# A change to a kernel

A Trainium2 kernel in raw Bass. Each change is traced through the code before it is run; then its result is given, and at the end why.

## The inputs

From the reference program:

~~~python
kernel_name = 'mk_vit_tower_cls_d1_tok_img1024_r4_c936fc'
~~~

The reference program's inputs, by name, type and shape:

~~~text
x: float32 [16, 3, 112, 112]
cls_tok: float32 [1, 1, 256]
L0_tok_W: float32 [256, 768]
L0_tok_b: float32 [256]
L0_attn_Wqkv: float32 [768, 256]
L0_attn_bqkv: float32 [768]
L0_attn_Wo: float32 [256, 256]
L0_attn_bo: float32 [256]
L0_ffn_w1: float32 [1024, 256]
L0_ffn_b1: float32 [1024]
L0_ffn_w2: float32 [256, 1024]
L0_ffn_b2: float32 [256]
~~~

## The kernel

This version passes the check below. Parts that the changes do not touch are left out, as marked.

~~~python
from contextlib import ExitStack
import concourse.bass as bass
from concourse import mybir
ALU = mybir.AluOpType
ACT = mybir.ActivationFunctionType
AX_X = mybir.AxisListType.X
F32 = mybir.dt.float32
F32R = mybir.dt.float32r
F16 = mybir.dt.float16
F8 = mybir.dt.float8e4
P = 128
IMAGES, TOKENS, D = 16, 50, 256
PATCHES = TOKENS - 1
TILE = 2 * TOKENS
TILES = IMAGES * TOKENS // TILE
PATCH_DIM = 768
KP = PATCH_DIM // P
KD = D // P
HEADS, HD = 16, 16
CHUNK = 3 * HD
QKV = HEADS * CHUNK
QUADS, QTOK = 4, 25
ROWS = QTOK * HEADS
QH = ROWS // TOKENS
SLOT = 64
IDLE_N = 256
LEAD = SLOT - TOKENS
USED = SLOT + TOKENS
CENTRED = 2
EXACT = 3
AHEAD = 5
FF = 4 * D
KF = FF // P
EPS = 1e-5
SCALE = float(HD) ** -0.5
CHUNKS = [[(0, 2), (2, 4), (4, 6)], [(0, 2), (2, 4), (4, 6)], [(0, 2), (2, 4), (4, 6)]]
PB = [(0, 2), (2, 5), (5, 8)]
FB = [(0, 2), (2, 4), (4, 7)]
SETS = [(0, 100), (100, 200), (200, 320), (320, 440), (440, 560), (560, 680), (680, 800)]
ENDS = [(b - 1) // TILE for a, b in SETS]
EXACT_FF = 0
def batch_of(batches, t):
    return [n for n, (a, b) in enumerate(batches) if a <= t < b][0]
def columns_of(b):
    return (PB[b][1] - PB[b][0]) * P
def cols_of(b):
    return (PB[b][1] - PB[b][0]) * 2 * PATCHES
def set_ending(t):
    return ENDS.index(t) if t in ENDS else None
def sets_before(t):
    return sum(e < t for e in ENDS)
def size(d):
    return SETS[d][1] - SETS[d][0]
def set_columns(a, b):
    return SETS[a][0], SETS[b - 1][1]
def moves(t):
    found = []
    for j in range(QUADS):
        first = t * TILE + j * QTOK
        for d, (a, b) in enumerate(SETS):
            z, e = max(a, first), min(b, first + QTOK)
            if z < e:
                found.append((32 * j + z - first, e - z, d, z - a))
    return found
def moved(d):
    return sum(m[2] == d for t in range(TILES) for m in moves(t))
def piece(b, c):
    return slice(*CHUNKS[b][c])
def build(nc, xt0, xt1, xt2, wt, wqkvt, wqkv_rows, wot, w1t, w2t, columns, bqkv_rows, bo_rows, b2_rows, identity, wmean_row, v_rows, out):
    xt = [xt0, xt1, xt2]
    with ExitStack() as ctx:
        def sb(name, shape, dt=F32):
            return ctx.enter_context(nc.sbuf_tensor(name, shape, dt))
        def sem(name):
            return ctx.enter_context(nc.semaphore(name))
        def halves(name, shape):
            return sb(name + "_hi", shape, F32R), sb(name + "_lo", shape, F32R)
        x0_sb = sb("x0_sb", [P, KP, cols_of(0)])
# ... lines 79 to 83 left out
        w1_sb = sb("w1_sb", [P, KD, FF])
# ... lines 85 to 88 left out
        w1_h = halves("w1", [P, KD, FF])
        w2_q = sb("w2_q", [P, KF, D], F8)
# ... lines 91 to 105 left out
        hfc0 = sb("hfc0", [P, KD, columns_of(0)])
        hf_h = [None, halves("hf1", [P, KD, columns_of(1)]), halves("hf2", [P, KD, columns_of(2)])]
        h0 = sb("h0", [P, 2, D])
        h0_bo = sb("h0_bo", [P, TILES, D])
        h1 = sb("h1", [P, len(SETS), D])
        stats = sb("stats", [P, 2, 2, 6])
        mv = sb("mv", [P, 2, 2, 2])
# ... lines 113 to 119 left out
        v_sb = sb("v_sb", [P, 2, 16, 32])
        shifted = sb("shifted", [P, 2, QH // 2, 2 * TOKENS])
        probs = sb("probs", [P, 2, QH // 2, P])
        probsT = sb("probsT", [P, 2, QH, TOKENS])
        att = sb("att", [P, 2, HEADS, 32])
        rsum = sb("rsum", [P, 2, HEADS])
        rmax = sb("rmax", [P, 2, QH])
        vals = sb("vals", [P, 2, HEADS, HD])
        valsT = sb("valsT", [P, KD, TILES * TILE])
        xn2T = sb("xn2T", [P, KD, set_columns(*FB[EXACT_FF])[1]])
        xn2T_h = halves("xn2T", [P, KD, TILES * TILE - set_columns(*FB[EXACT_FF])[1]])
        hq = sb("hq", [P, KF, TILES * TILE], F8)
        out_sb = x1_sb[:, :, :].rearrange("p k n -> p (k n)")[:, 0:4 * D].rearrange("p (s d) -> p s d", s=4)
        ff16 = x2_sb[:, 0, 0:D].bitcast(F16).rearrange("p (s d) -> p s d", s=2)
        psum = ctx.enter_context(nc.psum_tensor("psum", [P, 8, 512], F32))
        p_scores = psum[:, 0:2, :].rearrange("p b (g s) -> p b g s", s=SLOT)
        p_slots = psum[:, 0:2, :].rearrange("p b (g s) -> p (b g) s", s=SLOT)
        p_probsT = psum[:, 2:4, :]
        p_turn2 = psum[:, 3, 0:KD * P]
        p_att = psum[:, 4, :]
        p_wide = psum[:, 5:7, :]
        p_valsT = psum[:, 7, 0:KD * P]
        def patch_bank(b, m):
            return ((5, 6), (4, 7), (6, 5))[b][m]
        def p_h0(t):
            return psum[:, (2, 3, 3)[t] if t < 3 else 2, 0:D]
        p_mean = psum[:, 7, 0:columns_of(0)]
        def quads(x, t, k):
            b = batch_of(PB, t)
            return x[b][:, k, P * (t - PB[b][0]):P * (t - PB[b][0] + 1)]
        x_in = [[sem(f"x{b}_in{c}") for c in range(len(CHUNKS[b]))] for b in range(3)]
        w_in = [sem(f"w_in{c}") for c in range(len(CHUNKS[0]))]
        wqkv_in = [sem(f"wqkv_in{k}") for k in range(KD)]
        wo_in = sem("wo_in")
        w1_in = sem("w1_in")
        w2_in = sem("w2_in")
        ident_in = sem("ident_in")
# ... lines 157 to 192 left out
        kT_done = sem("kT_done")
        max_done = sem("max_done")
        shifted_done = sem("shifted_done")
        att_turned = sem("att_turned")
        rsum_done = sem("rsum_done")
        valsT_done = sem("valsT_done")
        h1_done = sem("h1_done")
        stats2_done = sem("stats2_done")
        mv2_done = sem("mv2_done")
        xn2T_done = sem("xn2T_done")
        xn2T_lo_done = sem("xn2T_lo_done")
        ff16_done = sem("ff16_done")
        wqkv_hi_done = sem("wqkv_hi_done")
        w1_hi_done = sem("w1_hi_done")
        w2q_done = sem("w2q_done")
        hf_done = sem("hf_done")
        h0_done = sem("h0_done")
        probs_done = sem("probs_done")
        probsT_done = sem("probsT_done")
        xn2_done = sem("xn2_done")
        xn2T_hi_done = sem("xn2T_hi_done")
        hq_done = sem("hq_done")
        pool_init = sem("pool_init")
# ... lines 216 to 220 left out
        h0bo_done = sem("h0bo_done")
        h0_in = [sem(f"h0_in{d}") for d in range(len(SETS))]
        vals_done = sem("vals_done")
        eps2_done = sem("eps2_done")
        rstd2_done = sem("rstd2_done")
        shift2_done = sem("shift2_done")
        out_done = sem("out_done")
        last_done = sem("last_done")
        ff1_order = [(f, m) for f in range(len(FB)) for m in range(KF)]
        ff1_at = {4: [0], 5: [2], 6: [4], 7: [6, 7, 8, 9]}
        ff1_mid = {4: [1], 5: [3], 6: [5]}
        ff1_bank = [(n + 1) % 2 for n in range(KF * len(FB))]
        def xn2T_out(d):
            n = FB[EXACT_FF][1]
            return (xn2T_done, d + 1) if d < n else (xn2T_lo_done, d - n + 1)
        def half_columns(a, b):
            a0 = set_columns(*FB[EXACT_FF])[1]
            return slice(set_columns(a, b)[0] - a0, set_columns(a, b)[1] - a0)
        def turned2(d):
            return p_turn2.rearrange("p (k n) -> p k n", k=KD)[:, :, 0:size(d)]
        def ff1_drained(n):
            same = [p for p in range(n) if ff1_bank[p] == ff1_bank[n]]
            return same[-1] + 1 if same else 0
        def v_keys(s, j):
            rows = v_rows[s, 32 * j:32 * j + QTOK].rearrange("n w -> (n w)").rearrange("(u q e) -> q u e", q=TOKENS, e=CHUNK)
            return rows[:, :, 2 * HD:]
        def store_out(queue, d, a, b):
            queue.dma_start(out[SETS[d][0] + a:SETS[d][0] + b, :],
                            out_sb[a:b, d % 4]).then_inc(out_stored[d % 4], 16)
        def all_stored(q):
            return sum(2 if d == len(SETS) - 1 else 1 for d in range(len(SETS)) if d % 4 == q)
        block = ctx.enter_context(nc.Block())
        @block.sync
        def _(sp):
            def load_w(c):
                kc = piece(0, c)
                sp.dma_start(w_sb[:, kc, :], wt[:, kc, :]).then_inc(w_in[c], 16)
            def load_x(b, c):
                kc = piece(b, c)
                sp.dma_start(x_sb[b][:, kc, :], xt[b][:, kc, :]).then_inc(x_in[b][c], 16)
            load_w(0)
            for c in range(1, len(CHUNKS[0])):
                load_w(c)
                load_x(0, c)
            load_x(1, 0)
            for k in range(KD):
                sp.dma_start(wqkv_sb[:, k, :], wqkvt[:, k, :]).then_inc(wqkv_in[k], 16)
            sp.dma_start(wqkv_r[:, :, :], wqkv_rows).then_inc(wqkv_r_in, 16)
            sp.dma_start(bqkv_sb[:, :], bqkv_rows).then_inc(bqkv_in, 16)
            for c in range(1, len(CHUNKS[1])):
                load_x(1, c)
            sp.dma_start(bo_sb[:, :], bo_rows).then_inc(bo_in, 16)
            for c in range(len(CHUNKS[2])):
                load_x(2, c)
            sp.dma_start(wo_sb[:, :, :], wot).then_inc(wo_in, 16)
            sp.dma_start(b2_sb[:, :], b2_rows).then_inc(b2_in, 16)
            def move_tokens(t):
                sp.wait_ge(h0bo_done, t + 1)
                for row, n, d, to in moves(t):
                    sp.dma_start(h1[to:to + n, d], h0_bo[row:row + n, t]).then_inc(h0_in[d], 16)
            sp.wait_ge(pool_init, 4)
            for t in range(TILES):
                s = t % 2
                sp.wait_ge(qkv_done, t + 1)
                if t >= 2:
                    sp.wait_ge(v_in[s], 16 * QUADS * (t // 2))
                sp.dma_start(v_rows[s], qkv_sb[:, s]).then_inc(v_stored, 16)
                sp.wait_ge(v_stored, 16 * (t + 1))
                if t >= 2:
                    sp.wait_ge(pe_att, t - 1)
                for j in range(QUADS):
                    first = LEAD + j // 2 * TOKENS
                    heads = slice(j % 2 * QH, (j % 2 + 1) * QH)
                    sp.dma_start(v_sb[first:first + TOKENS, s, heads, 0:HD], v_keys(s, j)).then_inc(v_in[s], 16)
                if t == 0:
                    sp.dma_start(w1_sb[:, :, :], w1t).then_inc(w1_in, 16)
                elif t == 1:
                    sp.dma_start(w2_sb[:, :, :], w2t).then_inc(w2_in, 16)
                move_tokens(t)
            last = len(SETS) - 1
            for d in range(last):
                sp.wait_ge(out_done, d + 1)
                store_out(sp, d, 0, size(d))
            sp.wait_ge(last_done, 1)
            store_out(sp, last, 0, 64)
            for q in range(4):
                sp.wait_ge(out_stored[q], 16 * all_stored(q))
        @block.tensor
        def _(pe):
            def product(dst, lhsT, rhs, first, last):
                pe.matmul(dst, lhsT[0], rhs[0], start=first, stop=False)
                pe.matmul(dst, lhsT[0], rhs[1], start=False, stop=False)
                return pe.matmul(dst, lhsT[1], rhs[0], start=False, stop=last)
            def keep_busy(n, bank):
                for _ in range(n):
                    pe.matmul(psum[:, bank, 0:IDLE_N].rearrange("p (r n) -> p r n", n=P), idle_in[:, :],
                              idle_in[:, :].unsqueeze(1).to_broadcast([P, IDLE_N // P, P]), start=True, stop=True)
            def patch(b, m, ks):
                n = cols_of(b)
                dst = psum[:, patch_bank(b, m), 0:n]
                for k in ks:
                    c = [a for a, z in CHUNKS[b]].index(k) if k in [a for a, z in CHUNKS[b]] else None
                    if c is not None:
                        pe.wait_ge(x_in[b][c], 16)
                        if b == 0:
                            pe.wait_ge(w_in[c], 16)
                    if k == 0 and b == 1:
                        pe.wait_ge(dve_init, 2)
                        if m == 1:
                            pe.wait_ge(hfc_done, KD)
                    if k == 0 and b == 2:
                        pe.wait_ge(qkv_done, 2 if m == 0 else 4)
                    last = pe.matmul(dst, w_sb[:, k, m * P:(m + 1) * P], x_sb[b][:, k, :],
                                     start=(k == 0), stop=(k == KP - 1))
                    if k == KP - 1:
                        last.then_inc(pe_patch, 1)
            def mean_of_tokens():
                pe.wait_ge(hf_done, KD)
                pe.wait_ge(pool_init, 1)
                for k in range(KD):
                    last = pe.matmul(p_mean, mean_by[:, :], hf[0][:, k, :], start=(k == 0), stop=(k == KD - 1))
                last.then_inc(pe_mean, 1)
            def turn_h0(t):
# ... lines 344 to 347 left out
                elif t == 2:
                    pe.wait_ge(probsT_done, 2)
                elif t <= 4:
                    pe.wait_ge(probsT_done, 3)
                    pe.wait_ge(h0_done, t)
                else:
                    pe.wait_ge(probsT_done, 2 * (t - 3) + 1)
                for k in range(KD):
                    last = pe.transpose(p_h0(t)[:, k * P:(k + 1) * P], quads(hf, t, k), ident)
                last.then_inc(pe_h0, 1)
            def qkv(t, n):
                b = batch_of(PB, t)
                if n == 0:
                    if t < CENTRED:
                        pe.wait_ge(hfc_done, KD)
                        for k in range(KD):
                            pe.wait_ge(wqkv_in[k], 16)
                    elif t < EXACT:
                        pe.wait_ge(hf_done, KD * (b + 1))
                        pe.wait_ge(wqkv_c_done, KD)
                    else:
                        pe.wait_ge(hf_lo_done, KD * b)
                        pe.wait_ge(wqkv_lo_done, KD)
                    if t >= 1:
                        pe.wait_ge(qkv_done, t)
                    if t == 4:
                        pe.wait_ge(hf_done, 3 * KD)
                if t > 4:
                    pieces = ff1_at[t - 1] + ff1_mid.get(t - 2, [])
                    drained = [p + 1 for p in pieces if ff1_bank[p] == n]
                    if drained:
                        pe.wait_ge(hq_done, max(drained))
                if t == 2 and n == 1:
                    pe.wait_ge(hf_done, 2 * KD + 1)
                part = slice(n * QKV // 2, (n + 1) * QKV // 2)
                for k in range(KD):
                    if t < CENTRED:
                        last = pe.matmul(p_wide[:, n, 0:QKV // 2], hfc0[:, k, t * P:(t + 1) * P], wqkv_sb[:, k, part],
                                         start=(k == 0), stop=(k == KD - 1))
                    elif t < EXACT:
                        last = pe.matmul(p_wide[:, n, 0:QKV // 2], quads(hf, t, k), wqkv_c[:, k, part],
                                         start=(k == 0), stop=(k == KD - 1))
                    else:
                        last = product(p_wide[:, n, 0:QKV // 2], [quads([h and h[half] for h in hf_h], t, k) for half in range(2)],
                                       [w[:, k, part] for w in wqkv_h], k == 0, k == KD - 1)
                if n == 1:
                    last.then_inc(pe_qkv, 1)
            def scores(t):
                pe.wait_ge(qT_done, t + 1)
                pe.wait_ge(kT_done, t + 1)
                if t == 0:
                    pe.wait_ge(dve_init, 1)
                else:
                    pe.wait_ge(shifted_done, 2 * t)
                for g in range(QH):
# ... lines 403 to 409 left out
            def turn_probs(t, b):
                pe.wait_ge(probs_done, 2 * t + b + 1)
                if b == 0:
                    if t != 1:
                        pe.wait_ge(h0_done, {0: 1, 2: 5, 3: 6, 4: 7}.get(t, TILES))
                else:
                    if t == 0:
                        pe.wait_ge(h0_done, 2)
                    if t == 1:
                        pe.wait_ge(h0_done, 3)
                    if t >= 3:
                        pe.wait_ge(*xn2T_out(sets_before(t - 2) - 1))
                if t >= 1:
                    pe.wait_ge(probsT_done, 2 * t - 1 + b)
                for i in range(QH // 2):
                    last = pe.transpose(p_probsT[:, b, i * P:i * P + USED], probs[0:USED, b, i, :], ident[0:USED, 0:USED])
                last.then_inc(pe_probsT, 1)
            def attend(t):
                pe.wait_ge(v_in[t % 2], 16 * QUADS * (t // 2 + 1))
                if t == 0:
                    pe.wait_ge(hf_done, KD + 1)
                    pe.wait_ge(pool_init, 4)
                else:
                    pe.wait_ge(att_turned, t)
                for g in range(QH):
                    h, i = g // (QH // 2), g % (QH // 2)
                    if i == 0:
                        pe.wait_ge(probsT_done, 2 * t + h + 1)
                    for a in range(2):
                        for b in range(2):
                            j = 2 * b + a
                            rows = slice(64, 64 + TOKENS) if b else slice(0, 64)
                            last = pe.matmul(p_att[32 * j:32 * j + 32, TOKENS * g:TOKENS * (g + 1)],
                                             v_sb[rows, t % 2, QH * a + g, :],
                                             probsT[rows, h, 2 * i + a, :], start=True, stop=True)
                last.then_inc(pe_att, 1)
            def turn_vals(t):
                pe.wait_ge(vals_done, t + 1)
                if t == 0:
                    pe.wait_ge(hf_done, 2 * KD)
                    pe.wait_ge(pool_init, 4)
                else:
                    pe.wait_ge(valsT_done, t)
                    pe.wait_ge(h1_done, sets_before(t))
                for k in range(KD):
                    heads = vals[:, t % 2, 8 * k:8 * k + 8, :].rearrange("p c d -> p (c d)")
                    last = pe.transpose(p_valsT[:, k * P:(k + 1) * P], heads, ident)
                last.then_inc(pe_valsT, 1)
            def project(d):
                a, b = SETS[d]
                if d == 0:
                    pe.wait_ge(wo_in, 16)
                pe.wait_ge(valsT_done, ENDS[d] + 1)
                for k in range(KD):
                    last = pe.matmul(psum[0:size(d), 7, 0:D], valsT[:, k, a:b], wo_sb[:, k, :],
                                     start=(k == 0), stop=(k == KD - 1))
                last.then_inc(pe_proj, 1)
            def turn2(d):
                n = size(d)
                pe.wait_ge(xn2_done, d + 1)
                pe.wait_ge(probsT_done, 2 * min(TILES, ENDS[d] + 3))
                if d >= 1:
                    pe.wait_ge(*xn2T_out(d - 1))
                for k in range(KD):
                    last = pe.transpose(p_turn2[:, k * P:k * P + n], xn2[0:n, d % 2, k * P:(k + 1) * P], ident[0:n, 0:n])
                last.then_inc(pe_turn2, 1)
            def ff1(n, iteration):
                f, m = ff1_order[n]
                a, b = FB[f]
                if n == 0:
                    pe.wait_ge(w1_in, 16)
                elif n == KF:
                    pe.wait_ge(w1_lo_done, KD)
                pe.wait_ge(*xn2T_out(b - 1))
                pe.wait_ge(qkv_done, min(TILES, iteration + 1))
                if ff1_drained(n):
                    pe.wait_ge(hq_done, ff1_drained(n))
                first, end = set_columns(a, b)
                for k in range(KD):
                    dst = p_wide[:, ff1_bank[n], 0:end - first]
                    if f == EXACT_FF:
                        last = pe.matmul(dst, w1_sb[:, k, m * P:(m + 1) * P], xn2T[:, k],
                                         start=(k == 0), stop=(k == KD - 1))
                    else:
                        last = product(dst, [w[:, k, m * P:(m + 1) * P] for w in w1_h],
                                       [x[:, k, half_columns(a, b)] for x in xn2T_h], k == 0, k == KD - 1)
                last.then_inc(pe_ff1, 1)
            def ff2(d, iteration):
                a, b = SETS[d]
                if d == 0:
                    pe.wait_ge(w2q_done, 2)
                f = batch_of(FB, d)
                if d > FB[f][0]:
                    pe.wait_ge(hq_done, KF * (f + 1))
                pe.wait_ge(shifted_done, min(2 * TILES, 2 * iteration + 2))
                if d >= 2:
                    pe.wait_ge(ff16_done, d - 1)
                for k in range(KF):
                    if d == FB[f][0]:
                        pe.wait_ge(hq_done, KF * f + k + 1)
                    last = pe.matmul(psum[0:size(d), d % 2, 0:D], hq[:, k, a:b], w2_q[:, k, :], start=(k == 0), stop=(k == KF - 1))
                last.then_inc(pe_ff2, 1)
            pe.wait_ge(idle_ready, 1)
            keep_busy(15, 7)
            for c, (a, z) in enumerate(CHUNKS[0]):
                for m in range(KD):
                    patch(0, m, range(a, z))
            patch(1, 0, range(0, 1))
            mean_of_tokens()
            turn_h0(0)
# ... lines 520 to 545 left out
            for i in range(2, TILES):
                scores(i)
                if i + 1 < TILES:
                    for n in ff1_at.get(i, []):
                        ff1(n, i)
                    if 3 <= i <= 5:
                        turn_h0(i + 2)
# ... lines 553 to 556 left out
                    qkv(i + 1, 1)
                else:
                    for n in ff1_at[i][:-1]:
                        ff1(n, i)
                    turn_vals(i - 1)
                    ff1(ff1_at[i][-1], i)
                turn_probs(i, 0)
                turn_probs(i, 1)
                if i == 2:
                    patch(2, 1, range(0, KP // 2))
                    turn_vals(i - 1)
                    patch(2, 1, range(KP // 2, KP))
                if set_ending(i - 1) is not None:
                    project(set_ending(i - 1))
                if i + 1 == TILES:
                    ff2(0, i)
                attend(i)
                for n in ff1_mid.get(i, []):
                    ff1(n, i + 1)
                if i + 2 == AHEAD:
                    qkv(AHEAD, 0)
                if set_ending(i - 2) is not None:
                    turn2(set_ending(i - 2))
            ff1(10, TILES)
            ff1(11, TILES)
            turn_vals(TILES - 1)
            ff1(12, TILES)
            project(6)
            turn2(5)
            for n in range(13, 16):
                ff1(n, TILES)
            ff2(1, TILES)
            turn2(6)
            ff2(2, TILES)
            ff2(3, TILES)
            for n in range(16, 24):
                ff1(n, TILES)
            for d in range(4, 7):
                ff2(d, TILES)
        @block.vector
        def _(dve):
            dve.memset(idle_in[:, :].bitcast(F32), 0.0).then_inc(idle_ready, 1)
            dve.memset(psum[:, 0:2, :].rearrange("p b n -> p (b n)"), 0.0).then_inc(dve_init, 1)
            dve.memset(p_att, 1.0).then_inc(dve_init, 1)
            def low(dst, src, hi):
                return dve.tensor_tensor(dst, src, hi, ALU.subtract)
            def centre(m):
                dve.wait_ge(pe_mean, 1)
                low(hfc0[:, m], hf[0][:, m], p_mean).then_inc(hfc_done, 1)
            def sum_weights():
                dve.wait_ge(wqkv_r_in, 16)
                dve.reduce_sum(wsum[:, :], wqkv_r[:, :, :], AX_X).then_inc(wsum_done, 1)
                dve.wait_ge(wsum_done, 1)
                dve.tensor_scalar(wmean[:, :], wsum[:, :], 1.0 / D, None, ALU.mult).then_inc(wmean_done, 1)
            def embed(m):
                dve.wait_ge(pe_patch, m + 1)
                dve.wait_ge(cols_in, 16)
                dve.wait_ge(pads_done, 1)
                images = hf[0][:, m].rearrange("p (i s) -> p i s", s=2 * 32)
                patches = psum[:, patch_bank(0, m), 0:cols_of(0)].rearrange("p (i s) -> p i s", s=PATCHES)
                by = tok_col[:, m:m + 1]
                dve.tensor_scalar(images[:, :, 1:QTOK], patches[:, :, 0:QTOK - 1], by, None, ALU.add)
                dve.tensor_scalar(images[:, :, 32:32 + QTOK], patches[:, :, QTOK - 1:], by, None,
                                  ALU.add).then_inc(hf_done, 1)
            def measure1(t):
                dve.wait_ge(pe_h0, t + 1)
                dve.wait_ge(h0_done, t + 1)
                dve.bn_stats(stats[:, 0, t % 2], h0[:, t % 2]).then_inc(stats1_done, 1)
            def gather1(t):
                dve.wait_ge(stats1_done, t + 1)
                if t >= 2:
                    dve.wait_ge(rstd1_done, t - 1)
                dve.bn_aggr(mv[:, 0, t % 2], stats[:, 0, t % 2]).then_inc(mv1_done, 1)
            def scale_qkv(t):
                dve.wait_ge(pe_qkv, t + 1)
                dve.wait_ge(rstd1_done, t + 1)
                if t == 0:
                    dve.wait_ge(bqkv_in, 16)
                if t >= 2:
                    dve.wait_ge(kT_done, t - 1)
                    dve.wait_ge(v_stored, 16 * (t - 1))
                dve.scalar_tensor_tensor(qkv_sb[:, t % 2].rearrange("p (n c) -> p n c", n=2),
                                         p_wide[:, :, 0:QKV // 2], rstd[:, 0, t % 2:t % 2 + 1],
                                         bqkv_sb[:, :].rearrange("p (n c) -> p n c", n=2),
                                         ALU.mult, ALU.add).then_inc(qkv_done, 1)
# ... lines 642 to 648 left out
            def turn_k(t):
                if t >= 2:
                    dve.wait_ge(pe_scores, t - 1)
                by_chunk = qkv_sb[:, t % 2].rearrange("p (c e) -> p c e", e=CHUNK)
                dve.transpose(kT[:, t % 2, LEAD:].rearrange("p (n c) -> p c n", c=HEADS),
                              by_chunk[:, :, HD:HD + 32]).then_inc(kT_done, 1)
            def maxima(t):
                dve.wait_ge(pe_scores, t + 1)
                if t >= 1:
                    dve.wait_ge(shifted_done, 2 * t)
                dve.reduce_max(rmax[:, :, :].rearrange("p b g -> p (b g)"), p_slots[:, :, 0:TOKENS],
                               AX_X).then_inc(max_done, 1)
# ... lines 661 to 670 left out
            def turn_att(t):
                dve.wait_ge(pe_att, t + 1)
                if t >= 2:
                    dve.wait_ge(vals_done, t - 1)
                dve.transpose(att[:, t % 2], p_att.rearrange("p (n c) -> p c n", c=HEADS)).then_inc(att_turned, 1)
            def invert(t):
                dve.wait_ge(att_turned, t + 1)
                dve.reciprocal(rsum[:, t % 2], att[:, t % 2, :, HD]).then_inc(rsum_done, 1)
            def add_attention(d):
                n = size(d)
                dve.wait_ge(pe_proj, d + 1)
                dve.wait_ge(h0_in[d], 16 * moved(d))
                dve.tensor_tensor(h1[0:n, d], psum[0:n, 7, 0:D], h1[0:n, d], ALU.add).then_inc(h1_done, 1)
            def measure2(d):
                n = size(d)
                dve.wait_ge(h1_done, d + 1)
                dve.bn_stats(stats[0:n, 1, d % 2], h1[0:n, d]).then_inc(stats2_done, 1)
            def gather2(d):
                n = size(d)
                dve.wait_ge(stats2_done, d + 1)
                if d >= 2:
                    dve.wait_ge(shift2_done, d - 1)
                dve.bn_aggr(mv[0:n, 1, d % 2], stats[0:n, 1, d % 2]).then_inc(mv2_done, 1)
            def low_turned2(d):
                dve.wait_ge(xn2T_hi_done, d - FB[EXACT_FF][1] + 1)
                part = half_columns(d, d + 1)
                low(xn2T_h[1][:, :, part], turned2(d), xn2T_h[0][:, :, part].bitcast(F32)).then_inc(xn2T_lo_done, 1)
            def round_out(d):
                n = size(d)
                dve.wait_ge(pe_ff2, d + 1)
                if d == 0:
                    dve.wait_ge(b2q_done, 1)
                if d >= 2:
                    dve.wait_ge(out_done, d - 1)
                dve.tensor_tensor(ff16[0:n, d % 2], psum[0:n, d % 2, 0:D], b2_q[0:n, :],
                                  ALU.add).then_inc(ff16_done, 1)
            embed(1)
# ... lines 708 to 739 left out
            for i in range(2, TILES):
# ... lines 741 to 744 left out
                    measure1(i + 1)
                    gather1(i + 1)
                maxima(i)
                shift(i, 0)
                shift(i, 1)
                if i == 2:
                    scale_qkv(3)
                    turn_att(1)
                    invert(1)
                if i == 6:
                    low_turned2(2)
                if 3 <= i < TILES - 1:
                    scale_qkv(i + 1)
                if i + 1 < TILES:
                    turn_q(i + 1)
                    turn_k(i + 1)
                if i == 2:
                    measure1(4)
                    gather1(4)
                if set_ending(i - 1) is not None:
                    add_attention(set_ending(i - 1))
                    measure2(set_ending(i - 1))
                    gather2(set_ending(i - 1))
                if i == 6:
                    low_turned2(3)
            turn_att(TILES - 1)
            invert(TILES - 1)
            low_turned2(4)
            round_out(0)
            add_attention(6)
            measure2(6)
            gather2(6)
            low_turned2(5)
            round_out(1)
            low_turned2(6)
            round_out(2)
            round_out(3)
            for d in range(4, 7):
                round_out(d)
            d = len(SETS) - 1
            n = size(d)
            dve.wait_ge(ff16_done, d + 1)
            dve.wait_ge(out_stored[d % 4], 16)
            dve.tensor_tensor(out_sb[0:n, d % 4], ff16[0:n, d % 2], h1[0:n, d], ALU.add).then_inc(last_done, 1)
        @block.scalar
        def _(act):
            def high(dst, src):
                return act.activation(dst, src, ACT.Copy)
            def embed(b, m):
                act.wait_ge(pe_patch, KD * b + m + 1)
                if b == 0 and m == 0:
                    act.wait_ge(cols_in, 16)
                if m == 0:
                    act.wait_ge(pads_done, b + 1)
                images = hf[b][:, m].rearrange("p (i s) -> p i s", s=2 * 32)
                patches = psum[:, patch_bank(b, m), 0:cols_of(b)].rearrange("p (i s) -> p i s", s=PATCHES)
                act.activation(images[:, :, 1:QTOK], patches[:, :, 0:QTOK - 1], ACT.Identity, bias=tok_col[:, m:m + 1])
                act.activation(images[:, :, 32:32 + QTOK], patches[:, :, QTOK - 1:], ACT.Identity,
                               bias=tok_col[:, m:m + 1]).then_inc(hf_done, 1)
            def high_tokens(b):
                first = max(EXACT - PB[b][0], 0) * P
                act.wait_ge(hf_done, KD * (b + 1))
                high(hf_h[b][0][:, :, first:], hf[b][:, :, first:]).then_inc(hf_hi_done, 1)
            def keep_h0(t):
                act.wait_ge(pe_h0, t + 1)
                if t >= 2:
                    act.wait_ge(stats1_done, t - 1)
                    act.wait_ge(h0bo_done, t - 1)
                act.activation(h0[:, t % 2], p_h0(t), ACT.Copy).then_inc(h0_done, 1)
            def normalise2(d):
                n = size(d)
                act.wait_ge(shift2_done, d + 1)
                if d >= 2:
                    act.wait_ge(pe_turn2, d - 1)
                act.activation(xn2[0:n, d % 2], h1[0:n, d], ACT.Identity, scale=rstd[0:n, 1, d % 2:d % 2 + 1],
                               bias=shift_by[0:n, 1, d % 2:d % 2 + 1]).then_inc(xn2_done, 1)
            def exponentials(t, b):
                n = 2 * t + b
                act.wait_ge(shifted_done, n + 1)
                if n >= 2:
                    act.wait_ge(pe_probsT, n - 1)
                act.activation(probs[:, b, :, LEAD:LEAD + 2 * TOKENS], shifted[:, b], ACT.Exp,
                               scale=SCALE).then_inc(probs_done, 1)
            def copy_probs(t, b):
                n = 2 * t + b
                act.wait_ge(pe_probsT, n + 1)
                if t >= 1:
                    act.wait_ge(pe_att, t)
                act.activation(probsT[:, b], p_probsT[:, b, :].rearrange("p (g s) -> p g s", s=SLOT)[:, :, 0:TOKENS],
                               ACT.Copy).then_inc(probsT_done, 1)
            def copy_vals(t):
                act.wait_ge(pe_valsT, t + 1)
                turned = p_valsT.rearrange("p (k j n) -> p k j n", k=KD, n=32)[:, :, :, 0:QTOK]
                act.activation(valsT[:, :, TILE * t:TILE * (t + 1)].rearrange("p k (j n) -> p k j n", j=QUADS), turned,
                               ACT.Copy).then_inc(valsT_done, 1)
            def high_turned2(d):
                act.wait_ge(pe_turn2, d + 1)
                if d < FB[EXACT_FF][1]:
                    act.activation(xn2T[:, :, slice(*SETS[d])], turned2(d), ACT.Copy).then_inc(xn2T_done, 1)
                else:
                    high(xn2T_h[0][:, :, half_columns(d, d + 1)], turned2(d)).then_inc(xn2T_hi_done, 1)
            def relu(n):
                f, m = ff1_order[n]
                a, b = FB[f]
                first, end = set_columns(a, b)
                act.wait_ge(pe_ff1, n + 1)
                act.activation(hq[:, m, first:end], p_wide[:, ff1_bank[n], 0:end - first], ACT.Relu,
                               bias=b1_col[:, m:m + 1], saturate=False).then_inc(hq_done, 1)
            act.dma_start(x_sb[0][:, piece(0, 0), :], xt[0][:, piece(0, 0), :]).then_inc(x_in[0][0], 16)
            act.dma_start(cols[:, :], columns).then_inc(cols_in, 16)
# ... lines 855 to 867 left out
            copy_probs(0, 1)
            for k in range(KD):
                act.wait_ge(wqkv_c_done, k + 1)
                high(wqkv_h[0][:, k], wqkv_c[:, k]).then_inc(wqkv_hi_done, 1)
            high_tokens(1)
            exponentials(1, 0)
            exponentials(1, 1)
            keep_h0(2)
            embed(2, 0)
            copy_probs(1, 0)
            copy_probs(1, 1)
            copy_vals(0)
            keep_h0(3)
            act.wait_ge(b2_in, 16)
            act.activation(b2_q[:, :], b2_sb[:, :], ACT.Copy).then_inc(b2q_done, 1)
            keep_h0(4)
            act.wait_ge(w1_in, 16)
            for k in range(KD):
                high(w1_h[0][:, k], w1_sb[:, k]).then_inc(w1_hi_done, 1)
            for i in range(2, TILES):
                if i == 3:
                    high_tokens(2)
                if i == TILES - 1:
                    for n in ff1_at[i][:-1]:
                        relu(n)
                    copy_vals(i - 1)
                else:
                    for n in ff1_at.get(i, []):
                        relu(n)
                    if 3 <= i <= 5:
                        keep_h0(i + 2)
# ... lines 899 to 902 left out
                if i == TILES - 1:
                    relu(ff1_at[i][-1])
                copy_probs(i, 0)
                copy_probs(i, 1)
                if i == 2:
                    copy_vals(i - 1)
                    embed(2, 1)
                d = set_ending(i - 2)
                if d is not None:
                    normalise2(d)
                for n in ff1_mid.get(i, []):
                    relu(n)
                if d is not None:
                    high_turned2(d)
                if 5 <= i <= 6:
                    part = slice((i - 5) * KF // 2, (i - 4) * KF // 2)
                    act.wait_ge(w2_in, 16)
                    act.activation(w2_q[:, part], w2_sb[:, part], ACT.Copy, saturate=False).then_inc(w2q_done, 1)
            relu(10)
            normalise2(5)
            relu(11)
            copy_vals(TILES - 1)
            relu(12)
            high_turned2(5)
            for n in range(13, 16):
                relu(n)
            normalise2(6)
            high_turned2(6)
            for n in range(16, 24):
                relu(n)
            last = len(SETS) - 1
            act.wait_ge(last_done, 1)
            store_out(act, last, 64, size(last))
        @block.gpsimd
        def _(pool):
            pool.memset(minus_half[:, :], -0.5)
            pool.memset(mean_by[:, :], 1.0 / D).then_inc(pool_init, 1)
            def fill_hf(b):
                pool.memset(hf[b], 0.0).then_inc(zeros_done, 1)
                if b == 0:
                    pool.wait_ge(cols_in, 16)
                pool.wait_ge(zeros_done, b + 1)
                for k in range(KD):
                    first = hf[b][:, k].rearrange("p (i s) -> p i s", s=2 * 32)[:, :, 0]
                    cls = pool.tensor_copy(first, cls_col[:, k:k + 1].to_broadcast([P, columns_of(b) // 64]))
                cls.then_inc(pads_done, 1)
            pool.memset(v_sb[:, :, :, :], 0.0).then_inc(pool_init, 1)
# ... lines 950 to 955 left out
            pool.memset(v_sb[:, :, :, HD:HD + 1], 1.0).then_inc(pool_init, 1)
            def low(dst, src, hi):
                return pool.tensor_tensor(dst, src, hi, ALU.subtract)
            def low_wqkv(k):
                pool.wait_ge(wqkv_hi_done, k + 1)
                low(wqkv_h[1][:, k], wqkv_c[:, k], wqkv_h[0][:, k].bitcast(F32)).then_inc(wqkv_lo_done, 1)
# ... lines 962 to 974 left out
            def norm1(t):
                if t >= 2:
                    pool.wait_ge(qkv_done, t - 1)
                scale_of(0, t, P, mv1_done, eps1_done, rstd1_done, None)
            def low_tokens(b):
                first = max(EXACT - PB[b][0], 0) * P
                pool.wait_ge(hf_hi_done, b)
                for m in range(KD):
                    low(hf_h[b][1][:, m, first:], hf[b][:, m, first:],
                        hf_h[b][0][:, m, first:].bitcast(F32)).then_inc(hf_lo_done, 1)
            def low_w1(k):
                pool.wait_ge(w1_hi_done, k + 1)
                low(w1_h[1][:, k], w1_sb[:, k], w1_h[0][:, k].bitcast(F32)).then_inc(w1_lo_done, 1)
            def norm2(d):
                if d >= 2:
                    pool.wait_ge(xn2_done, d - 1)
                scale_of(1, d, size(d), mv2_done, eps2_done, rstd2_done, shift2_done)
            def add_bo(t):
                if t == 0:
                    pool.wait_ge(bo_in, 16)
                pool.wait_ge(h0_done, t + 1)
                pool.tensor_tensor(h0_bo[:, t], h0[:, t % 2], bo_sb[:, :], ALU.add).then_inc(h0bo_done, 1)
            def divide(t):
                pool.wait_ge(rsum_done, t + 1)
                if t >= 2:
                    pool.wait_ge(pe_valsT, t - 1)
                r = rsum[:, t % 2, :].unsqueeze(2).to_broadcast([P, HEADS, HD])
                pool.tensor_tensor(vals[:, t % 2], att[:, t % 2, :, 0:HD], r, ALU.mult).then_inc(vals_done, 1)
            def finish(d):
                n = size(d)
                pool.wait_ge(ff16_done, d + 1)
                if d >= 4:
                    pool.wait_ge(out_stored[d % 4], 16)
                pool.tensor_tensor(out_sb[0:n, d % 4], ff16[0:n, d % 2], h1[0:n, d], ALU.add).then_inc(out_done, 1)
# ... lines 1009 to 1014 left out
                low(wqkv_c[:, k], wqkv_sb[:, k], wmean_all[:, :]).then_inc(wqkv_c_done, 1)
            for k in range(KD):
                low_wqkv(k)
            norm1(2)
            divide(0)
            low_tokens(1)
            add_bo(2)
            norm1(3)
            add_bo(3)
            for i in range(2, TILES):
                divide(i - 1)
                if 3 <= i < TILES - 1:
                    norm1(i + 1)
                if i == 3:
                    low_tokens(2)
                if set_ending(i - 2) is not None:
                    norm2(set_ending(i - 2))
                if 3 <= i < TILES - 1:
                    add_bo(i + 1)
                if i == 2 or i == 6:
                    low_w1(i // 6)
            norm2(5)
            divide(TILES - 1)
            finish(0)
            norm2(6)
            for d in range(1, 6):
                finish(d)
def kernel(x, cls_tok, L0_tok_W, L0_tok_b, L0_attn_Wqkv, L0_attn_bqkv, L0_attn_Wo, L0_attn_bo,
           L0_ffn_w1, L0_ffn_b1, L0_ffn_w2, L0_ffn_b2):
    import numpy as np
    import concourse.bacc as bacc
    from concourse.bass_utils import run_bass_kernel_spmd as run
    def blocks(w):
        w = np.asarray(w)
        return np.ascontiguousarray(w.reshape(-1, P, w.shape[1]).transpose(1, 0, 2))
    def rows(b, n):
        return np.ascontiguousarray(np.broadcast_to(np.asarray(b).reshape(1, -1), (n, np.asarray(b).size)))
    def column(b):
        return np.asarray(b).reshape(-1, P).T
# ... lines 1054 to 1073 left out
    args = [nc.dram_tensor(f"in_{n}", a.shape, F32, kind="ExternalInput").ap() for n, a in arrays.items()]
    wmean_row = nc.dram_tensor("wmean_row", (QKV,), F32, kind="Internal").ap()
    v_rows = nc.dram_tensor("v_rows", (2, P, QKV), F32, kind="Internal").ap()
    out = nc.dram_tensor("out_0", (IMAGES * TOKENS, D), F32, kind="ExternalOutput").ap()
# ... lines 1078 to 1081 left out
~~~

## The check

Each version is built for the chip and then run in the instruction-level simulator with its race detector on. The run must end, and the outputs must be finite and agree with the reference within bounds. A version can fail by a data race, a semaphore race, a deadlock, NaN or inf, wrong values, a read of memory that it has not written, or a refusal by the build. The simulator fills memory that was never written with NaN and refuses most reads of bytes that still belong to an earlier tile.

## Change 1, to the kernel above

~~~diff
--- before.py
+++ after.py
@@ -35,10 +35,9 @@
 SCALE = float(HD) ** -0.5
 CHUNKS = [[(0, 2), (2, 4), (4, 6)], [(0, 2), (2, 4), (4, 6)], [(0, 2), (2, 4), (4, 6)]]
 PB = [(0, 2), (2, 5), (5, 8)]
-FB = [(0, 2), (2, 4), (4, 7)]
-SETS = [(0, 100), (100, 200), (200, 320), (320, 440), (440, 560), (560, 680), (680, 800)]
+FB = [(0, 3), (3, 5), (5, 7)]
+SETS = [(0, 100), (100, 200), (200, 288), (288, 416), (416, 544), (544, 672), (672, 800)]
 ENDS = [(b - 1) // TILE for a, b in SETS]
-EXACT_FF = 0
 def batch_of(batches, t):
     return [n for n, (a, b) in enumerate(batches) if a <= t < b][0]
 def columns_of(b):
@@ -126,8 +125,7 @@
         rmax = sb("rmax", [P, 2, QH])
         vals = sb("vals", [P, 2, HEADS, HD])
         valsT = sb("valsT", [P, KD, TILES * TILE])
-        xn2T = sb("xn2T", [P, KD, set_columns(*FB[EXACT_FF])[1]])
-        xn2T_h = halves("xn2T", [P, KD, TILES * TILE - set_columns(*FB[EXACT_FF])[1]])
+        xn2T_h = halves("xn2T", [P, KD, TILES * TILE])
         hq = sb("hq", [P, KF, TILES * TILE], F8)
         out_sb = x1_sb[:, :, :].rearrange("p k n -> p (k n)")[:, 0:4 * D].rearrange("p (s d) -> p s d", s=4)
         ff16 = x2_sb[:, 0, 0:D].bitcast(F16).rearrange("p (s d) -> p s d", s=2)
@@ -199,7 +197,6 @@
         h1_done = sem("h1_done")
         stats2_done = sem("stats2_done")
         mv2_done = sem("mv2_done")
-        xn2T_done = sem("xn2T_done")
         xn2T_lo_done = sem("xn2T_lo_done")
         ff16_done = sem("ff16_done")
         wqkv_hi_done = sem("wqkv_hi_done")
@@ -227,15 +224,9 @@
         out_done = sem("out_done")
         last_done = sem("last_done")
         ff1_order = [(f, m) for f in range(len(FB)) for m in range(KF)]
-        ff1_at = {4: [0], 5: [2], 6: [4], 7: [6, 7, 8, 9]}
-        ff1_mid = {4: [1], 5: [3], 6: [5]}
+        ff1_at = {6: [1, 2], 7: [4, 5, 6]}
+        ff1_mid = {5: [0], 6: [3], 7: [7]}
         ff1_bank = [(n + 1) % 2 for n in range(KF * len(FB))]
-        def xn2T_out(d):
-            n = FB[EXACT_FF][1]
-            return (xn2T_done, d + 1) if d < n else (xn2T_lo_done, d - n + 1)
-        def half_columns(a, b):
-            a0 = set_columns(*FB[EXACT_FF])[1]
-            return slice(set_columns(a, b)[0] - a0, set_columns(a, b)[1] - a0)
         def turned2(d):
             return p_turn2.rearrange("p (k n) -> p k n", k=KD)[:, :, 0:size(d)]
         def ff1_drained(n):
@@ -373,7 +364,7 @@
                     if t == 4:
                         pe.wait_ge(hf_done, 3 * KD)
                 if t > 4:
-                    pieces = ff1_at[t - 1] + ff1_mid.get(t - 2, [])
+                    pieces = ff1_at.get(t - 1, []) + ff1_mid.get(t - 2, [])
                     drained = [p + 1 for p in pieces if ff1_bank[p] == n]
                     if drained:
                         pe.wait_ge(hq_done, max(drained))
@@ -418,7 +409,7 @@
                     if t == 1:
                         pe.wait_ge(h0_done, 3)
                     if t >= 3:
-                        pe.wait_ge(*xn2T_out(sets_before(t - 2) - 1))
+                        pe.wait_ge(xn2T_lo_done, sets_before(t - 2))
                 if t >= 1:
                     pe.wait_ge(probsT_done, 2 * t - 1 + b)
                 for i in range(QH // 2):
@@ -469,7 +460,7 @@
                 pe.wait_ge(xn2_done, d + 1)
                 pe.wait_ge(probsT_done, 2 * min(TILES, ENDS[d] + 3))
                 if d >= 1:
-                    pe.wait_ge(*xn2T_out(d - 1))
+                    pe.wait_ge(xn2T_lo_done, d)
                 for k in range(KD):
                     last = pe.transpose(p_turn2[:, k * P:k * P + n], xn2[0:n, d % 2, k * P:(k + 1) * P], ident[0:n, 0:n])
                 last.then_inc(pe_turn2, 1)
@@ -477,28 +468,23 @@
                 f, m = ff1_order[n]
                 a, b = FB[f]
                 if n == 0:
-                    pe.wait_ge(w1_in, 16)
-                elif n == KF:
                     pe.wait_ge(w1_lo_done, KD)
-                pe.wait_ge(*xn2T_out(b - 1))
+                pe.wait_ge(xn2T_lo_done, b)
                 pe.wait_ge(qkv_done, min(TILES, iteration + 1))
                 if ff1_drained(n):
                     pe.wait_ge(hq_done, ff1_drained(n))
                 first, end = set_columns(a, b)
                 for k in range(KD):
                     dst = p_wide[:, ff1_bank[n], 0:end - first]
-                    if f == EXACT_FF:
-                        last = pe.matmul(dst, w1_sb[:, k, m * P:(m + 1) * P], xn2T[:, k],
-                                         start=(k == 0), stop=(k == KD - 1))
-                    else:
-                        last = product(dst, [w[:, k, m * P:(m + 1) * P] for w in w1_h],
-                                       [x[:, k, half_columns(a, b)] for x in xn2T_h], k == 0, k == KD - 1)
+                    last = product(dst, [w[:, k, m * P:(m + 1) * P] for w in w1_h],
+                                   [x[:, k, first:end] for x in xn2T_h], k == 0, k == KD - 1)
                 last.then_inc(pe_ff1, 1)
             def ff2(d, iteration):
-                a, b = SETS[d]
+                f = batch_of(FB, d)
+                a = SETS[d][0]
+                b = min(a + P, set_columns(*FB[f])[1])
                 if d == 0:
                     pe.wait_ge(w2q_done, 2)
-                f = batch_of(FB, d)
                 if d > FB[f][0]:
                     pe.wait_ge(hq_done, KF * (f + 1))
                 pe.wait_ge(shifted_done, min(2 * TILES, 2 * iteration + 2))
@@ -507,7 +493,7 @@
                 for k in range(KF):
                     if d == FB[f][0]:
                         pe.wait_ge(hq_done, KF * f + k + 1)
-                    last = pe.matmul(psum[0:size(d), d % 2, 0:D], hq[:, k, a:b], w2_q[:, k, :], start=(k == 0), stop=(k == KF - 1))
+                    last = pe.matmul(psum[0:b - a, d % 2, 0:D], hq[:, k, a:b], w2_q[:, k, :], start=(k == 0), stop=(k == KF - 1))
                 last.then_inc(pe_ff2, 1)
             pe.wait_ge(idle_ready, 1)
             keep_busy(15, 7)
@@ -577,21 +563,22 @@
                     qkv(AHEAD, 0)
                 if set_ending(i - 2) is not None:
                     turn2(set_ending(i - 2))
-            ff1(10, TILES)
-            ff1(11, TILES)
+            ff2(1, TILES)
             turn_vals(TILES - 1)
-            ff1(12, TILES)
+            ff1(8, TILES)
             project(6)
             turn2(5)
-            for n in range(13, 16):
+            for n in range(9, 14):
                 ff1(n, TILES)
-            ff2(1, TILES)
+            ff2(2, TILES)
             turn2(6)
-            ff2(2, TILES)
+            for n in range(14, 16):
+                ff1(n, TILES)
             ff2(3, TILES)
+            ff2(4, TILES)
             for n in range(16, 24):
                 ff1(n, TILES)
-            for d in range(4, 7):
+            for d in range(5, 7):
                 ff2(d, TILES)
         @block.vector
         def _(dve):
@@ -692,8 +679,8 @@
                     dve.wait_ge(shift2_done, d - 1)
                 dve.bn_aggr(mv[0:n, 1, d % 2], stats[0:n, 1, d % 2]).then_inc(mv2_done, 1)
             def low_turned2(d):
-                dve.wait_ge(xn2T_hi_done, d - FB[EXACT_FF][1] + 1)
-                part = half_columns(d, d + 1)
+                dve.wait_ge(xn2T_hi_done, d + 1)
+                part = slice(*SETS[d])
                 low(xn2T_h[1][:, :, part], turned2(d), xn2T_h[0][:, :, part].bitcast(F32)).then_inc(xn2T_lo_done, 1)
             def round_out(d):
                 n = size(d)
@@ -751,8 +738,8 @@
                     scale_qkv(3)
                     turn_att(1)
                     invert(1)
-                if i == 6:
-                    low_turned2(2)
+                if i >= 3 and set_ending(i - 3) is not None:
+                    low_turned2(set_ending(i - 3))
                 if 3 <= i < TILES - 1:
                     scale_qkv(i + 1)
                 if i + 1 < TILES:
@@ -765,8 +752,6 @@
                     add_attention(set_ending(i - 1))
                     measure2(set_ending(i - 1))
                     gather2(set_ending(i - 1))
-                if i == 6:
-                    low_turned2(3)
             turn_att(TILES - 1)
             invert(TILES - 1)
             low_turned2(4)
@@ -776,10 +761,9 @@
             gather2(6)
             low_turned2(5)
             round_out(1)
+            round_out(2)
             low_turned2(6)
-            round_out(2)
-            round_out(3)
-            for d in range(4, 7):
+            for d in range(3, 7):
                 round_out(d)
             d = len(SETS) - 1
             n = size(d)
@@ -839,10 +823,7 @@
                                ACT.Copy).then_inc(valsT_done, 1)
             def high_turned2(d):
                 act.wait_ge(pe_turn2, d + 1)
-                if d < FB[EXACT_FF][1]:
-                    act.activation(xn2T[:, :, slice(*SETS[d])], turned2(d), ACT.Copy).then_inc(xn2T_done, 1)
-                else:
-                    high(xn2T_h[0][:, :, half_columns(d, d + 1)], turned2(d)).then_inc(xn2T_hi_done, 1)
+                high(xn2T_h[0][:, :, slice(*SETS[d])], turned2(d)).then_inc(xn2T_hi_done, 1)
             def relu(n):
                 f, m = ff1_order[n]
                 a, b = FB[f]
@@ -874,6 +855,9 @@
             exponentials(1, 1)
             keep_h0(2)
             embed(2, 0)
+            act.wait_ge(w1_in, 16)
+            for k in range(KD):
+                high(w1_h[0][:, k], w1_sb[:, k]).then_inc(w1_hi_done, 1)
             copy_probs(1, 0)
             copy_probs(1, 1)
             copy_vals(0)
@@ -881,9 +865,6 @@
             act.wait_ge(b2_in, 16)
             act.activation(b2_q[:, :], b2_sb[:, :], ACT.Copy).then_inc(b2q_done, 1)
             keep_h0(4)
-            act.wait_ge(w1_in, 16)
-            for k in range(KD):
-                high(w1_h[0][:, k], w1_sb[:, k]).then_inc(w1_hi_done, 1)
             for i in range(2, TILES):
                 if i == 3:
                     high_tokens(2)
@@ -918,16 +899,16 @@
                     part = slice((i - 5) * KF // 2, (i - 4) * KF // 2)
                     act.wait_ge(w2_in, 16)
                     act.activation(w2_q[:, part], w2_sb[:, part], ACT.Copy, saturate=False).then_inc(w2q_done, 1)
-            relu(10)
             normalise2(5)
-            relu(11)
             copy_vals(TILES - 1)
-            relu(12)
+            relu(8)
             high_turned2(5)
-            for n in range(13, 16):
+            for n in range(9, 14):
                 relu(n)
             normalise2(6)
             high_turned2(6)
+            for n in range(14, 16):
+                relu(n)
             for n in range(16, 24):
                 relu(n)
             last = len(SETS) - 1
@@ -1021,6 +1002,7 @@
             add_bo(2)
             norm1(3)
             add_bo(3)
+            low_w1(0)
             for i in range(2, TILES):
                 divide(i - 1)
                 if 3 <= i < TILES - 1:
@@ -1031,8 +1013,8 @@
                     norm2(set_ending(i - 2))
                 if 3 <= i < TILES - 1:
                     add_bo(i + 1)
-                if i == 2 or i == 6:
-                    low_w1(i // 6)
+                if i == 2:
+                    low_w1(1)
             norm2(5)
             divide(TILES - 1)
             finish(0)
~~~

### Trace

1. Hunks in order.
- Constants: FB becomes (0,3),(3,5),(5,7), SETS is recut, and EXACT_FF goes.
- `xn2T` goes, and `xn2T_h` covers 800 columns.
- Semaphore `xn2T_done` goes.
- `ff1_at` and `ff1_mid` change; `xn2T_out` and `half_columns` go.
- PE `qkv`: `ff1_at.get(t - 1, [])`.
- `turn_probs` and `turn2` wait on `xn2T_lo_done`.
- `ff1` always uses the split product and waits for `w1_lo_done`; `ff2` reads up to 128 columns and writes `psum[0:b - a, d % 2]`.
- PE tail is reordered.
- DVE: `low_turned2` covers every set, issued at `i - 3` and in the tail; the `round_out` tail is reordered.
- ACT: `high_turned2` always makes halves; the w1 high halves move earlier; the relu tail is reordered.
- Pool: `low_w1(0)` moves before the loop and `low_w1(1)` to i = 2.

2. Set arithmetic. Sizes are 100, 100, 88, 128, 128, 128, 128. ENDS = (b-1)//100 gives 0, 1, 2, 4, 5, 6, 7, where the earlier list was 0, 1, 3, 4, 5, 6, 7. All sizes fit 128 partitions. FB column ranges are 0–288, 288–544 and 544–800, so each ff1 output is at most 288 fp32, inside one 512-fp32 bank.

3. Space. `xn2T` freed 2*200*4 = 1600 bytes per partition. The halves go from 2*2*600*4 = 9600 to 2*2*800*4 = 12800. Net growth is 1600 bytes; the total cannot be formed, since allocations are left out.

4. Do the new waits on `xn2T_lo_done` have producers? DVE issues `low_turned2(set_ending(i - 3))`: i = 3 gives set 0, i = 4 set 1, i = 5 set 2, i = 6 none, i = 7 set 3. Sets 4, 5, 6 follow in the tail. `turn_probs(3, 1)` needs sets_before(1) = 1. DVE's `low_turned2(0)` comes after `shift(3, 1)`, which depends on `scores(3)`, already ahead of `turn_probs` on PE. `turn_probs(5, 1)` needs sets_before(3) = 3, met by i = 5. `turn_probs(7, 1)` needs sets_before(5) = 4, met by `low_turned2(3)` at i = 7. That one waits `xn2T_hi_done` 4 from `high_turned2(3)`, issued on ACT at i = 6 after PE's `turn2(3)` at i = 6. These waits close.

5. Set 2 now ends a tile earlier. PE i = 3 issues `project(2)`, needing `valsT_done` 3. DVE i = 3 issues `add_attention(2)`, so h1_done reaches 3, and `turn_vals(3)` waits sets_before(3) = 3. Pool's `norm2(2)` and ACT's `normalise2(2)` come at i = 4, with PE's `turn2(2)` at i = 4. `turn2(2)` waits `probsT_done` 2*min(8, 5) = 10, which is `copy_probs(4, 1)`, ACT's work before `normalise2(2)`. Consistent. The tokens for set 2 come from `move_tokens(2)`, as `moves` recomputes counts from SETS. The inside of `scale_of` is left out.

6. The weights. `low_w1(0)` waits `w1_hi_done` 1, incremented by ACT before `copy_probs(1, 0)`. ACT there waits only `w1_in` 16, whose DMA SP issues at t = 0. SP reaches that DMA after `qkv_done` 1, and the loads to `v_sb` at t = 0 need no PE work from a later tile. `ff1(0)` waits `w1_lo_done` KD = 2, reached at Pool's i = 2. No cycle here on the printed lines.

7. Early pieces of ff1. KF = FF // P = 1024 // 128 = 8, so pieces 0–7 are batch 0, 8–15 batch 1, 16–23 batch 2. `ff1_order[n] = (n // 8, n % 8)`. Piece 0 is issued at i = 5 in the mid list: it waits `xn2T_lo_done` 3 (DVE i = 5) and `qkv_done` min(8, 6+1) = 7, which is `scale_qkv(6)`, DVE i = 5. It proceeds. Pieces 1, 2 go at i = 6, after `scores(6)`, waiting `qkv_done` 7, piece 2 with an `hq_done` drain from the previous piece on the same bank. Piece 3 goes after `attend(6)`, waiting `qkv_done` 8, met by `scale_qkv(7)` at DVE i = 6. `qkv(7, n)` waits for pieces ff1_at[6] + ff1_mid[5] = 1, 2, 0: bank of n is (n+1)%2, so pieces 0 and 2 are in bank 1 and piece 1 in bank 0. The waits are `hq_done` 2 and 3, both from pieces already issued ahead of the n = 1 half; the other half's exact place is partly in lines left out.

8. Iteration i = 7 on PE, in printed order. After `scores(7)`, the else branch issues `ff1_at[7][:-1]` = 4, 5, then `turn_vals(6)`, then `ff1(6)`. Then `turn_probs(7, 0)`, `turn_probs(7, 1)`, `project(5)`, then under `if i + 1 == TILES:` `ff2(0, i)`, then `attend(7)`, then `for n in ff1_mid.get(i, [])`, which is `ff1(7, 8)`.

9. Question: can `ff2(0, 7)` run before piece 7? For d = 0, f = batch_of(FB, 0) = 0 and FB[0][0] = 0, so the loop takes `pe.wait_ge(hq_done, KF * f + k + 1)` for each k. At k = 7 the wait is `hq_done` >= 8. The only increment of `hq_done` printed is in `relu`, one per piece, each behind `act.wait_ge(pe_ff1, n + 1)`. Pieces issued before `ff2(0)` are 0, 1, 2, 3, 4, 5, 6: seven. So `hq_done` can reach 7.

10. Is an eighth `relu` available by another path? ACT's eighth is `relu(7)`, in `for n in ff1_mid.get(i, [])` at i = 7, and it waits `pe_ff1` 8. The eighth `pe_ff1` increment is on the last matmul of `ff1(7)`, which stands behind `attend(7)` and so behind the blocked wait on the same PE stream. The Trainium skill's TensorE page allows only LDWEIGHTS to be pulled ahead of in-flight MATMULs and keeps matmuls in program order, so nothing moves `ff1(7)` past the wait. PE waits on `hq_done` 8, ACT waits on `pe_ff1` 8.

11. Checking against the earlier lists: `ff1_at[7]` held 6, 7, 8, 9, all ahead of `ff2(0)`, so `hq_done` 8 was reachable. The left-out lines between `turn_h0(i + 2)` and `qkv(i + 1, 1)` belong to the branch `i + 1 < TILES` and are untouched by the diff; they do not run at i = 7. The diff has no hunk over the `ff2(0, i)` call. The cycle is fixed by program order, on every schedule.

12. Remaining places. `ff2` widening: d = 0 reads hq 0–128, d = 1 reads 100–228, d = 2 reads 200–288; all lie in batch 0 and are written by its relus. Output rows beyond `size(d)` are never read by `round_out`. In the tail, `ff2(2)` waits `ff16_done` 1 and `ff2(3)` waits 2, in line with DVE's `round_out(0)`, `round_out(1)`. `round_out(2)` needs `out_done` 1 from `finish(0)`. Nothing worse appears there, and none of it is reached.

13. Weighing: the wait for `hq_done` 8 in `ff2(0, 7)` ahead of `ff1(7)` is certain on every schedule. The unformed space total is only a possibility with 1600 bytes of growth. The forecast is a hang: PE stops at k = 7 of `ff2(0)`, and ACT at `relu(7)`.

Verdict before the run: it deadlocks (chance of passing: 3 in 100).

### Result

The version deadlocked.

~~~text
DeadlockException: Deadlock detected!
simulate(): machine quiescent with 9 timeline(s) still parked — deadlock:
  Core 0: PE waits for ACT, ACT waits for PE.
  Core 0: PE is stuck at I-1218 (Matmult, kernel.py:496): hq_done (Sem178) is 7 and must be >= 8. ACT I-2053 (Activation, kernel.py:832) would add 1, but ACT is stuck at it; 16 more instructions would add to it.
  Core 0: ACT is stuck at I-2053 (Activation, kernel.py:832): pe_ff1 (Sem145) is 7 and must be >= 8. PE I-1263 (Matmult, kernel.py:304) would add 1, but comes 40 instructions after I-1218, where PE is stuck; 16 more instructions would add to it.
  Core 0: PL is stuck at I-2257 (EventSemaphore, just before kernel.py:983): rsum_done (Sem162) is 7 and must be >= 8. DVE I-1800 (Reciprocal, kernel.py:665) would add 1, but comes 2 instructions after I-1797, where DVE is stuck.
  Core 0: DVE is stuck at I-1797 (EventSemaphore, just before kernel.py:662): pe_att (Sem141) is 7 and must be >= 8. PE I-1254 (Matmult, kernel.py:433) would add 1, but comes 33 instructions after I-1218, where PE is stuck.
  Core 0: SP is stuck at I-186 (DMACopy, kernel.py:239): out_done (Sem197) is 0 and must be >= 1. PL I-2260 (TensorTensor, kernel.py:989) would add 1, but comes 2 instructions after I-2257, where PL is stuck; 5 more instructions would add to it.
~~~

## Trying a fix

Steps 9 and 10 found it: hq_done stays at 7 of 8 in ff2(0, 7), and pe_ff1 stays at 7 of 8 at relu(7). The repair must put piece 7 ahead of ff2(0, i) on both PE and ACT; appending it to ff1_at[7] does both at once.

~~~diff
--- before.py
+++ after.py
@@ -225,6 +225,6 @@
         last_done = sem("last_done")
         ff1_order = [(f, m) for f in range(len(FB)) for m in range(KF)]
-        ff1_at = {6: [1, 2], 7: [4, 5, 6]}
-        ff1_mid = {5: [0], 6: [3], 7: [7]}
+        ff1_at = {6: [1, 2], 7: [4, 5, 6, 7]}
+        ff1_mid = {5: [0], 6: [3]}
         ff1_bank = [(n + 1) % 2 for n in range(KF * len(FB))]
         def turned2(d):
~~~

PE now issues pieces 4, 5, 6, then turn_vals(6), then piece 7; ACT runs relu 4 to 6, copy_vals(6), then relu(7), before copy_probs(7, 0). Piece 7 waits for hq_done 6, already served, so ff2(0, 7) gets its eighth count. Piece numbering and banks stay as they are, and no storage is added. The tail, never reached before, closes when its waits are followed in printed order; a race hidden there is the remaining risk. Chance of passing: 90 in 100.

The patched version passed the check.

The run confirms the order (not run on a chip). The patch cures the fault and keeps the new batches and split products, but gives up piece 7's place after `attend(7)`: it now precedes `turn_probs(7, 0)`. "must put piece 7 ahead of ff2(0, i) on both PE and ACT" is false for ACT: moving the `ff2(0, i)` call behind `ff1(7)` on PE alone would mend the order too.

## Why change 1 failed

The deciding rule comes from the code: a wait cannot precede, on the same stream, the only work that leads to its count. Before the change, the lists put all eight batch-0 pieces ahead of `ff2(0, i)`, and that order was the protection. A chip would hang too (not run): the Trainium skill's TensorE page pulls only LDWEIGHTS ahead and keeps MATMULs in program order.

The trace in hindsight. The forecast of a hang was right. Steps 9 and 10 decided it, and both hold. The space total that step 3 left open is settled by the result: the failing version was built and simulated, so it fits. Step 12's tail was not reached in the failing run; the patched version runs it in the printed order and passes. Step 7 noted left-out lines for the place of the first `qkv` half, and step 5 for the inside of `scale_of`; neither carries the finding.

To carry over. When pieces of a producing stage are moved between per-iteration lists, count for each consumer on the same engine how many pieces stand ahead of it, and compare that count with the highest semaphore value it waits for.
